# Delta-rule chunk recurrence: one key-times-state matmul for both heads, with new PSUM banks and semaphore counts

A Trainium2 kernel in raw Bass, reviewed for correctness before it was run.

## The reference

~~~python
import numpy as np
import jax
import jax.numpy as jnp
def _softmax(x, axis=-1):
    return jax.nn.softmax(x, axis=axis)
def _gelu(x):
    return jax.nn.gelu(x, approximate=True)
def _silu(x):
    return jax.nn.silu(x)
def _sigmoid(x):
    return jax.nn.sigmoid(x)
def _layernorm(x, axis=-1, eps=1e-05):
    m = jnp.mean(x, axis=axis, keepdims=True)
    v = jnp.var(x, axis=axis, keepdims=True)
    return (x - m) / jnp.sqrt(v + eps)
def _scatter_add(tgt, idx, src, axis=0):
    return tgt.at[idx].add(src)
def _segment_sum(src, seg, n):
    return jax.ops.segment_sum(src, seg, n)
kernel_name = 'mk_recurrent_d2_jaxref_r8_5a699d'
def setup_inputs(seed: int=0):
    np.random.seed(seed)
    _w = jnp.asarray
    def _L0_attn_setup():
        import math
        import jax, jax.numpy as jnp
        import numpy as np
        B, T, D = (2, 256, 256)
        NH, NKV = (32, 8)
        HD = D // NH
        key = jax.random.key(seed)
        kx, kq, kk, kv, ko = jax.random.split(key, 5)
        s = 1.0 / math.sqrt(D)
        return {'x': jax.random.normal(kx, (B, T, D), dtype=jnp.float32), 'wq': jax.random.normal(kq, (D, NH * HD), dtype=jnp.float32) * s, 'wk': jax.random.normal(kk, (D, NKV * HD), dtype=jnp.float32) * s, 'wv': jax.random.normal(kv, (D, NKV * HD), dtype=jnp.float32) * s, 'wo': jax.random.normal(ko, (NH * HD, D), dtype=jnp.float32) * s}
    _L0_attn_in = _L0_attn_setup()
    def _L0_ffn_setup():
        import jax, jax.numpy as jnp
        import numpy as np
        NUM_EXPERTS = 32
        TOP_K = 4
        HIDDEN = 256
        INTER = 96
        key = jax.random.key(seed)
        k1, k2, k3, k4 = jax.random.split(key, 4)
        hidden_states = jax.random.normal(k1, (4, 64, HIDDEN), dtype=jnp.float32)
        gate = jax.random.normal(k2, (HIDDEN, NUM_EXPERTS), dtype=jnp.float32) * 0.02
        gate_up_proj = jax.random.normal(k3, (NUM_EXPERTS, HIDDEN, 2 * INTER), dtype=jnp.float32) * 0.02
        down_proj = jax.random.normal(k4, (NUM_EXPERTS, INTER, HIDDEN), dtype=jnp.float32) * 0.02
        return {'hidden_states': hidden_states, 'gate': gate, 'gate_up_proj': gate_up_proj, 'down_proj': down_proj}
    _L0_ffn_in = _L0_ffn_setup()
    def _L1_attn_setup():
        import jax, jax.numpy as jnp
        import numpy as np
        NV, NK, DK, DV, KC = (32, 16, 128, 128, 4)
        EPS = 1e-06
        def _silu(x):
            return x * jax.nn.sigmoid(x)
        def _l2norm(x):
            return x * jax.lax.rsqrt(jnp.sum(x * x, axis=-1, keepdims=True) + EPS)
        def _gated_delta_rule(q, k, v, g, beta):
            tm = lambda x: jnp.moveaxis(x, 1, 0)
            B, T, H = (q.shape[0], q.shape[1], q.shape[2])
            S0 = jnp.zeros((B, H, q.shape[-1], v.shape[-1]), q.dtype)
            def step(S, xs):
                qt, kt, vt, gt, bt = xs
                S = S * jnp.exp(gt)[..., None, None]
                kS = jnp.einsum('bhk,bhkv->bhv', kt, S)
                S = S + bt[..., None, None] * kt[..., :, None] * (vt - kS)[..., None, :]
                o = jnp.einsum('bhk,bhkv->bhv', qt, S)
                return (S, o)
            _, o = jax.lax.scan(step, S0, (tm(q), tm(k), tm(v), tm(g), tm(beta)))
            return jnp.moveaxis(o, 0, 1)
        key = jax.random.key(seed)
        ks = jax.random.split(key, 10)
        B, T, D = (2, 512, 256)
        key_dim, value_dim = (NK * DK, NV * DV)
        conv_dim = 2 * key_dim + value_dim
        s = 0.02
        return {'hidden_states': jax.random.normal(ks[0], (B, T, D), jnp.float32), 'W_qkv': jax.random.normal(ks[1], (D, conv_dim), jnp.float32) * s, 'W_z': jax.random.normal(ks[2], (D, value_dim), jnp.float32) * s, 'W_b': jax.random.normal(ks[3], (D, NV), jnp.float32) * s, 'W_a': jax.random.normal(ks[4], (D, NV), jnp.float32) * s, 'conv_w': jax.random.normal(ks[5], (conv_dim, KC), jnp.float32) * 0.2, 'dt_bias': jnp.ones((NV,), jnp.float32), 'A_log': jnp.log(jax.random.uniform(ks[6], (NV,), jnp.float32, 0.5, 16.0)), 'norm_w': jnp.ones((DV,), jnp.float32), 'W_out': jax.random.normal(ks[7], (value_dim, D), jnp.float32) * s}
    _L1_attn_in = _L1_attn_setup()
    def _L1_ffn_setup():
        import jax, jax.numpy as jnp
        import numpy as np
        H = 256
        I = 176
        E = 8
        K = 2
        B, S = (2, 256)
        key = jax.random.key(seed)
        k0, k1, k2, k3, k4 = jax.random.split(key, 5)
        scale = 1.0 / np.sqrt(H)
        x = jax.random.normal(k0, (B, S, H), dtype=jnp.float32)
        Wr = jax.random.normal(k1, (H, E), dtype=jnp.float32) * scale
        Wg = jax.random.normal(k2, (E, H, I), dtype=jnp.float32) * scale
        Wu = jax.random.normal(k3, (E, H, I), dtype=jnp.float32) * scale
        Wd = jax.random.normal(k4, (E, I, H), dtype=jnp.float32) * (1.0 / np.sqrt(I))
        return {'x': x, 'Wr': Wr, 'Wg': Wg, 'Wu': Wu, 'Wd': Wd}
    _L1_ffn_in = _L1_ffn_setup()
    _d = {'L0_attn_x': _L0_attn_in['x'], 'L0_attn_wq': _L0_attn_in['wq'], 'L0_attn_wk': _L0_attn_in['wk'], 'L0_attn_wv': _L0_attn_in['wv'], 'L0_attn_wo': _L0_attn_in['wo'], 'L0_ffn_gate': _L0_ffn_in['gate'], 'L0_ffn_gate_up_proj': _L0_ffn_in['gate_up_proj'], 'L0_ffn_down_proj': _L0_ffn_in['down_proj'], 'L1_attn_W_qkv': _L1_attn_in['W_qkv'], 'L1_attn_W_z': _L1_attn_in['W_z'], 'L1_attn_W_b': _L1_attn_in['W_b'], 'L1_attn_W_a': _L1_attn_in['W_a'], 'L1_attn_conv_w': _L1_attn_in['conv_w'], 'L1_attn_dt_bias': _L1_attn_in['dt_bias'], 'L1_attn_A_log': _L1_attn_in['A_log'], 'L1_attn_norm_w': _L1_attn_in['norm_w'], 'L1_attn_W_out': _L1_attn_in['W_out'], 'L1_ffn_Wr': _L1_ffn_in['Wr'], 'L1_ffn_Wg': _L1_ffn_in['Wg'], 'L1_ffn_Wu': _L1_ffn_in['Wu'], 'L1_ffn_Wd': _L1_ffn_in['Wd']}
    _x0 = _d['L0_attn_x']
    _d['L0_attn_x'] = jax.random.normal(jax.random.fold_in(jax.random.key(seed), 1), (1, 1024, 256), dtype=_x0.dtype)
    del _x0
    return _d
def reference(L0_attn_x, L0_attn_wq, L0_attn_wk, L0_attn_wv, L0_attn_wo, L0_ffn_gate, L0_ffn_gate_up_proj, L0_ffn_down_proj, L1_attn_W_qkv, L1_attn_W_z, L1_attn_W_b, L1_attn_W_a, L1_attn_conv_w, L1_attn_dt_bias, L1_attn_A_log, L1_attn_norm_w, L1_attn_W_out, L1_ffn_Wr, L1_ffn_Wg, L1_ffn_Wu, L1_ffn_Wd):
    def _L0_attn_ref(x, wq, wk, wv, wo):
        import math
        import jax, jax.numpy as jnp
        import numpy as np
        B, T, D = (2, 256, 256)
        NH, NKV = (32, 8)
        HD = D // NH
        bsz, seqlen, _ = x.shape
        q = (x @ wq).reshape(bsz, seqlen, NH, HD).transpose(0, 2, 1, 3)
        k = (x @ wk).reshape(bsz, seqlen, NKV, HD).transpose(0, 2, 1, 3)
        v = (x @ wv).reshape(bsz, seqlen, NKV, HD).transpose(0, 2, 1, 3)
        rep = NH // NKV
        k = jnp.repeat(k, rep, axis=1)
        v = jnp.repeat(v, rep, axis=1)
        att = jnp.einsum('bhqd,bhkd->bhqk', q.astype(jnp.float32), k.astype(jnp.float32)) / math.sqrt(HD)
        mask = jnp.triu(jnp.ones((seqlen, seqlen), dtype=bool), k=1)
        att = jnp.where(mask[None, None, :, :], -jnp.inf, att)
        att = jax.nn.softmax(att, axis=-1)
        y = jnp.einsum('bhqk,bhkd->bhqd', att, v.astype(jnp.float32)).astype(q.dtype)
        y = y.transpose(0, 2, 1, 3).reshape(bsz, seqlen, NH * HD)
        return y @ wo
    def _L0_ffn_ref(hidden_states, gate, gate_up_proj, down_proj):
        import jax, jax.numpy as jnp
        import numpy as np
        NUM_EXPERTS = 32
        TOP_K = 4
        HIDDEN = 256
        INTER = 96
        batch_size = hidden_states.shape[0]
        x = hidden_states.reshape(-1, HIDDEN)
        num_tokens = x.shape[0]
        router_logits = jnp.einsum('TD,DE->TE', x, gate)
        routing_weights = jax.nn.softmax(router_logits.astype(jnp.float32), axis=-1)
        top_k_weights, top_k_indices = jax.lax.top_k(routing_weights, TOP_K)
        top_k_weights = top_k_weights / top_k_weights.sum(axis=-1, keepdims=True)
        top_k_weights = top_k_weights.astype(x.dtype)
        router_weights = jnp.zeros((num_tokens, NUM_EXPERTS), dtype=x.dtype)
        token_indices = jnp.broadcast_to(jnp.arange(num_tokens)[:, None], top_k_indices.shape)
        router_weights = router_weights.at[token_indices, top_k_indices].set(top_k_weights)
        gate_up = jnp.einsum('TD,EDF->TEF', x, gate_up_proj)
        g, u = jnp.split(gate_up, 2, axis=-1)
        gated = u * jax.nn.silu(g)
        next_states = jnp.einsum('TEF,EFD->TED', gated, down_proj)
        next_states = (next_states * router_weights[..., None]).sum(axis=1)
        return next_states.reshape(batch_size, -1, HIDDEN)
    def _L1_attn_ref(hidden_states, W_qkv, W_z, W_b, W_a, conv_w, dt_bias, A_log, norm_w, W_out):
        import jax, jax.numpy as jnp
        import numpy as np
        NV, NK, DK, DV, KC = (32, 16, 128, 128, 4)
        EPS = 1e-06
        def _silu(x):
            return x * jax.nn.sigmoid(x)
        def _l2norm(x):
            return x * jax.lax.rsqrt(jnp.sum(x * x, axis=-1, keepdims=True) + EPS)
        def _gated_delta_rule(q, k, v, g, beta):
            tm = lambda x: jnp.moveaxis(x, 1, 0)
            B, T, H = (q.shape[0], q.shape[1], q.shape[2])
            S0 = jnp.zeros((B, H, q.shape[-1], v.shape[-1]), q.dtype)
            def step(S, xs):
                qt, kt, vt, gt, bt = xs
                S = S * jnp.exp(gt)[..., None, None]
                kS = jnp.einsum('bhk,bhkv->bhv', kt, S)
                S = S + bt[..., None, None] * kt[..., :, None] * (vt - kS)[..., None, :]
                o = jnp.einsum('bhk,bhkv->bhv', qt, S)
                return (S, o)
            _, o = jax.lax.scan(step, S0, (tm(q), tm(k), tm(v), tm(g), tm(beta)))
            return jnp.moveaxis(o, 0, 1)
        B, T, D = hidden_states.shape
        key_dim, value_dim = (NK * DK, NV * DV)
        mixed = hidden_states @ W_qkv
        z = (hidden_states @ W_z).reshape(B, T, NV, DV)
        beta = jax.nn.sigmoid(hidden_states @ W_b)
        a = hidden_states @ W_a
        g = -jnp.exp(A_log) * jax.nn.softplus(a + dt_bias)
        xp = jnp.pad(mixed, ((0, 0), (KC - 1, 0), (0, 0)))
        conv = sum((xp[:, i:i + T, :] * conv_w[:, i] for i in range(KC)))
        mixed = _silu(conv)
        q, k, v = jnp.split(mixed, [key_dim, 2 * key_dim], axis=-1)
        q = q.reshape(B, T, NK, DK)
        k = k.reshape(B, T, NK, DK)
        v = v.reshape(B, T, NV, DV)
        rep = NV // NK
        q = jnp.repeat(q, rep, axis=2)
        k = jnp.repeat(k, rep, axis=2)
        q = _l2norm(q) * DK ** (-0.5)
        k = _l2norm(k)
        o = _gated_delta_rule(q, k, v, g, beta)
        var = jnp.mean(o * o, axis=-1, keepdims=True)
        o = o * jax.lax.rsqrt(var + 1e-06) * norm_w * _silu(z)
        return o.reshape(B, T, value_dim) @ W_out
    def _L1_ffn_ref(x, Wr, Wg, Wu, Wd):
        import jax, jax.numpy as jnp
        import numpy as np
        H = 256
        I = 176
        E = 8
        K = 2
        B, S = (2, 256)
        router_logits = jnp.einsum('bsh,he->bse', x, Wr)
        probs = jax.nn.softmax(router_logits.astype(jnp.float32), axis=-1)
        topk_w, topk_idx = jax.lax.top_k(probs, K)
        topk_w = topk_w / jnp.sum(topk_w, axis=-1, keepdims=True)
        onehot = jax.nn.one_hot(topk_idx, E, dtype=topk_w.dtype)
        combine = jnp.einsum('bsk,bske->bse', topk_w, onehot)
        g = jnp.einsum('bsh,ehi->besi', x, Wg)
        u = jnp.einsum('bsh,ehi->besi', x, Wu)
        h = jax.nn.silu(g) * u
        y = jnp.einsum('besi,eih->besh', h, Wd)
        out = jnp.einsum('bse,besh->bsh', combine.astype(x.dtype), y)
        return out
    x = L0_attn_x
    xn = _layernorm(x, axis=-1)
    s = _L0_attn_ref(xn, L0_attn_wq, L0_attn_wk, L0_attn_wv, L0_attn_wo)
    g = _silu(_L0_ffn_ref(xn, L0_ffn_gate, L0_ffn_gate_up_proj, L0_ffn_down_proj))
    x = x + s * g
    xn = _layernorm(x, axis=-1)
    s = _L1_attn_ref(xn, L1_attn_W_qkv, L1_attn_W_z, L1_attn_W_b, L1_attn_W_a, L1_attn_conv_w, L1_attn_dt_bias, L1_attn_A_log, L1_attn_norm_w, L1_attn_W_out)
    g = _silu(_L1_ffn_ref(xn, L1_ffn_Wr, L1_ffn_Wg, L1_ffn_Wu, L1_ffn_Wd))
    x = x + s * g
    return x
_drawn_inputs = setup_inputs
def setup_inputs(seed=0):
    import zlib
    import numpy as np
    out = dict(_drawn_inputs(seed))
    spreads = {'L1_attn_dt_bias': (1.0, 0.6), 'L1_attn_norm_w': (1.0, 0.6)}
    factors = {'L0_attn_wq': 8.0,
     'L0_attn_wk': 8.0,
     'L0_attn_wv': 8.0,
     'L0_attn_wo': 8.0,
     'L0_ffn_gate': 8.0,
     'L0_ffn_gate_up_proj': 8.0,
     'L0_ffn_down_proj': 8.0,
     'L1_attn_W_qkv': 4.528,
     'L1_attn_W_z': 4.567,
     'L1_attn_W_b': 8.0,
     'L1_attn_W_a': 8.0,
     'L1_attn_conv_w': 4.551,
     'L1_attn_A_log': 8.0,
     'L1_attn_W_out': 4.544,
     'L1_ffn_Wr': 5.241,
     'L1_ffn_Wg': 4.948,
     'L1_ffn_Wu': 4.63,
     'L1_ffn_Wd': 4.614}
    for name, (base, spread) in spreads.items():
        noise = np.random.default_rng([zlib.crc32(name.encode()), seed]).standard_normal(out[name].shape)
        drawn = base * np.exp(spread * noise) if base else spread * noise
        out[name] = jnp.asarray(drawn.astype(out[name].dtype))
    for name, factor in factors.items():
        out[name] = (out[name] * factor).astype(out[name].dtype)
    return out
~~~

## The kernel before

This version passed the check below.

Parts that the change does not touch are left out, as marked.

~~~python
from contextlib import ExitStack
import numpy as np
import concourse.bass as bass
from concourse import mybir
ALU = mybir.AluOpType
ACT = mybir.ActivationFunctionType
AX = mybir.AxisListType
F32 = mybir.dt.float32
BF16 = mybir.dt.bfloat16
I32 = mybir.dt.int32
P = 128
T, D = 1024, 256
NC = T // P
KT = D // P
HALF = 512
NH, NKV, HD = 32, 8, 8
REP = NH // NKV
E0, TOP0, F0 = 32, 4, 96
G0 = 4
TILES0 = G0 * F0 // P
E1, TOP1, F1 = 8, 2, 176
TILES1 = E1 * F1 // P
ESEL = 32
NV, NK, DK = 32, 16, 128
TAPS = 4
LEVELS = 7
UNITS = 2 * NC
NEG = -1e30
PAIRS = [(0, 0), (0, 1), (1, 0), (1, 1), (0, 2), (2, 0)]
QROWS = HD * len(PAIRS)
SCALE = float(HD) ** -0.5
LN_EPS = 1e-5
class Memory:
    pass
class Chain:
# ... lines 36 to 42 left out
    def link(self, instruction):
        self(instruction)
        self.wait()
def dve_layer_norm(dve, step, x, st, mv, xn, s_var, s_rstd, rstd):
    for c in range(NC):
        step(dve.bn_stats(st[:, c, :], x[:, c, :]))
# ... lines 49 to 69 left out
def dve_route(dve, step, logits, n_exp, k, rev, w, b, s_logit, s_exp, w3b, w3f):
# ... lines 71 to 92 left out
    step.link(dve.tensor_tensor(acc[:, :, 0:n_exp], pick[:, :, 0:n_exp], pr[:, :, 0:n_exp], ALU.mult))
    step.link(dve.tensor_reduce(r1[:, :], acc[:, :, 0:n_exp], AX.X, ALU.add))
    step.link(dve.reciprocal(r1[:, :], r1[:, :]))
    step.link(dve.tensor_tensor(acc[:, :, 0:n_exp], acc[:, :, 0:n_exp], col(r1), ALU.mult))
# ... lines 97 to 102 left out
def build(nc, x, w_attn, w_o, gate0, gu0, down0, w_conv, w_tap, w_z, w_out, w_ba, dt_bias, a_log, norm_w,
          router1, gu1, down1, out):
    with ExitStack() as ctx:
        m = Memory()
        def sb(name, shape, dt=F32):
            return ctx.enter_context(nc.sbuf_tensor(name, shape, dt))
        m.ps = ctx.enter_context(nc.psum_tensor("ps", [P, 8, HALF], F32))
# ... lines 110 to 123 left out
        m.yacc = sb("yacc", [P, NC, D])
        m.st = sb("bn_st", [P, NC, 6])
        m.mv = sb("bn_mv", [P, NC, 2])
        m.rstd = sb("rstd", [P, NC])
        with ExitStack() as l0:
            def sb0(name, shape, dt=F32):
                return l0.enter_context(nc.sbuf_tensor(name, shape, dt))
# ... lines 131 to 146 left out
        with ExitStack() as l1:
            m.sel1 = l1.enter_context(nc.sbuf_tensor("sel1", [P, E1 * F1], BF16))
            m.wT3 = l1.enter_context(nc.sbuf_tensor("l1_wT3", [P, T], BF16))
# ... lines 150 to 153 left out
def stage_inputs(nc, m, x, w_attn, w_o, gate0):
    with ExitStack() as ctx:
        def sb(name, shape, dt=F32):
            return ctx.enter_context(nc.sbuf_tensor(name, shape, dt))
        def sem(name):
            return ctx.enter_context(nc.semaphore(name))
        ps = m.ps
        NQ, NKC = NH * HD, NKV * HD
# ... lines 162 to 170 left out
        scratch_q = nc.dram_tensor("scratch_q", [3, NQ, T], BF16).ap()
        scratch_k = nc.dram_tensor("scratch_k", [3, NKC, T], BF16).ap()
# ... lines 173 to 242 left out
        def _(dve):
            step = Chain(dve, s_dve)
            dve.wait_ge(in_x, 16)
            dve_layer_norm(dve, step, m.x, m.st, m.mv, m.xn, s_var, s_rstd, m.rstd)
            step.wait()
            dve.memset(m.qst[:], 0.0).then_inc(s_zero, 1)
# ... lines 249 to 312 left out
def stage_moe0_and_maxima(nc, m, gu0, down0):
    PASSES = E0 // G0
    FW = G0 * F0
    SBANKS = REP * 12
    NJ = 2 * TILES0
    with ExitStack() as ctx:
        def sb(name, shape, dt=F32):
            return ctx.enter_context(nc.sbuf_tensor(name, shape, dt))
        def sem(name):
            return ctx.enter_context(nc.semaphore(name))
# ... lines 323 to 332 left out
        scratch_m = nc.dram_tensor("scratch_m", [3, NH, T], BF16).ap()
# ... lines 334 to 359 left out
        def _(pe):
            pe.sem_inc(s_gu, 1)
            pe.sem_inc(s_dn, 1)
            with pe.Fori(0, PASSES) as i:
                n_bank = 0
                order = [(hh, b) for hh in range(REP) for b in score_banks(hh)]
                def score_bank():
# ... lines 367 to 371 left out
                    mm = pe.matmul(ps[:, bank, 0:cols], m.qst[:, bass.ds(i * REP + hh, 1), qt * P:(qt + 1) * P],
                                   m.kst[:, bass.ds(i, 1), half * HALF:half * HALF + cols],
                                   start=True, stop=not diag)
                    if diag:
                        mm = pe.matmul(ps[:, bank, cols - P:cols], m.future[:], m.identb[:], start=False, stop=True)
                    mm.then_inc(s_sc, 1)
                    n_bank += 1
                pe.wait_ge(s_wgu, i * 16 + 16)
                for j in range(NJ):
# ... lines 381 to 394 left out
                    pe.matmul(ps[:, 4, :], m.sel0[0:3 * ESEL, bass.ds(i * FW + tile * P, P)], m.wT3[0:3 * ESEL, cols],
                              start=True, stop=True).then_inc(s_w, 1)
                    score_bank()
                pe.wait_ge(s_wd, i * 16 + 16)
# ... lines 399 to 428 left out
        def _(dve):
# ... lines 430 to 436 left out
            with dve.Fori(0, PASSES) as i:
# ... lines 438 to 446 left out
                def hidden(j):
# ... lines 448 to 450 left out
                    dve.scalar_tensor_tensor(out=gs[:, j % 2, :], in0=th[:, j % 2, :], scalar=1.0, in1=ps[:, 2 * (j % 2), :],
                                             op0=ALU.add, op1=ALU.mult).then_inc(s_gs, 1)
                    if j < NJ - 1:
                        maximum()
# ... lines 455 to 476 left out
                for c2 in range(NC // 2):
# ... lines 478 to 481 left out
                    dve.tensor_tensor(m.yacc[:, 2 * c2:2 * c2 + 2, :], m.yacc[:, 2 * c2:2 * c2 + 2, :],
                                      ps[:, 5 - c2 % 2, :].rearrange("p (c d) -> p c d", c=2), ALU.add).then_inc(s_y, 1)
                    maximum()
                assert n_bank == SBANKS
# ... lines 486 to 494 left out
def stage_attention(nc, m):
    with ExitStack() as ctx:
        def sb(name, shape, dt=F32):
            return ctx.enter_context(nc.sbuf_tensor(name, shape, dt))
        def sem(name):
            return ctx.enter_context(nc.semaphore(name))
# ... lines 501 to 512 left out
        UN = NC * REP
        @block.tensor
        def _(pe):
            pe.sem_inc(s_pv, 2)
            with pe.Fori(0, NKV) as i:
# ... lines 518 to 531 left out
                for kt in range(NC):
                    cols = T - kt * P
                    for h in range(REP):
# ... lines 535 to 538 left out
                        while done < cols:
                            w = min(HALF, cols - done)
                            mm = pe.matmul(ps[:, b0 + done // HALF, 0:w], m.kst[:, bass.ds(i, 1), kt * P:(kt + 1) * P],
                                           m.qst[:, bass.ds(i * REP + h, 1), kt * P + done:kt * P + done + w],
                                           start=True, stop=done > 0)
                            if done == 0:
                                mm = pe.matmul(ps[:, b0, 0:P], m.identb[:], m.future[:], start=False, stop=True)
                            done += w
                        mm.then_inc(s_sc, 1)
# ... lines 548 to 588 left out
        def _(dve):
# ... lines 590 to 603 left out
            dve.wait_ge(s_inv, 1)
            step.link(dve.scalar_tensor_tensor(out=m.yacc[:], in0=tanh_y, scalar=1.0, in1=m.yacc[:], op0=ALU.add, op1=ALU.mult))
            dve.wait_ge(s_s, 1)
            src = ps[:, 0:4, :].rearrange("p b (c d) -> p (b c) d", d=D)
            step.link(dve.scalar_tensor_tensor(out=m.yacc[:], in0=m.yacc[:], scalar=0.5, in1=src, op0=ALU.mult, op1=ALU.mult))
            step.link(dve.tensor_tensor(m.x[:], m.x[:], m.yacc[:], ALU.add))
def stage_store(nc, m, out):
    with ExitStack() as ctx:
        s_out = ctx.enter_context(nc.semaphore("out_stored"))
# ... lines 613 to 617 left out
def stage_l1_inputs(nc, m, router1, w_ba, dt_bias, a_log, norm_w, w_tap):
    with ExitStack() as ctx:
        def sb(name, shape, dt=F32):
            return ctx.enter_context(nc.sbuf_tensor("l1_" + name, shape, dt))
        def sem(name):
            return ctx.enter_context(nc.semaphore(name))
# ... lines 624 to 658 left out
        def _(pe):
# ... lines 660 to 674 left out
            gall = m.g[:, 0:NV, :].rearrange("p h c -> p (h c)")
            pe.matmul(ps[:, 6, 0:NV * NC], m.upto[:], gall, start=True, stop=True)
            pe.matmul(ps[:, 6, NV * NC:], m.after[:], gall, start=True, stop=True)
            pe.matmul(ps[:, 7, 0:NV * NC], m.ones[:], gall, start=True, stop=True).then_inc(s_gc, 1)
            pe.wait_ge(s_w3, 1)
            for c in range(NC):
# ... lines 681 to 699 left out
        def _(dve):
            step = Chain(dve, s_dve)
            dve_layer_norm(dve, step, m.x, m.st, m.mv, m.xn, s_var, s_rstd, m.rstd)
            dve.wait_ge(in_w, 96)
            step.link(dve.tensor_scalar(m.norm_w[:], nw[:], 0.5, None, ALU.mult))
# ... lines 705 to 710 left out
            step.link(dve.tensor_copy(beta, ba[:, 0:NV, :]))
            step.link(dve.tensor_tensor(za[:], ba[:, NV:, :], dtb[:].unsqueeze(2).broadcast_to(full), ALU.add))
            step.link(dve.scalar_tensor_tensor(out=sa[:], in0=za[:], scalar=-1.0, in1=za[:], op0=ALU.mult, op1=ALU.min))
            dve.sem_inc(s_ab, 1)
            dve.wait_ge(s_eab, 3)
            step.link(dve.tensor_scalar(beta, beta, 1.0, None, ALU.add))
            step.link(dve.reciprocal(beta, beta))
            step.link(dve.tensor_copy(m.beta[:, NV:, :], m.beta[:, 0:2, :]))
            step.link(dve.tensor_scalar(sa[:], ea[:], 2.0, None, ALU.add))
            step.link(dve.reciprocal(sa[:], sa[:]))
            step.link(dve.tensor_tensor(sa[:], sa[:], ea[:], ALU.mult))
            step.link(dve.tensor_tensor(s2[:], sa[:], sa[:], ALU.mult))
            step.link(dve.tensor_scalar(pol[:], s2[:], 1.0 / 15, 1.0 / 13, ALU.mult, ALU.add))
            for n in (11, 9, 7, 5, 3, 1):
                step.link(dve.tensor_tensor(pol[:], pol[:], s2[:], ALU.mult))
                step.link(dve.tensor_scalar(pol[:], pol[:], 1.0 / n, None, ALU.add))
            step.link(dve.scalar_tensor_tensor(out=pol[:], in0=pol[:], scalar=2.0, in1=sa[:], op0=ALU.mult, op1=ALU.mult))
            step.link(dve.scalar_tensor_tensor(out=pol[:], in0=za[:], scalar=0.0, in1=pol[:], op0=ALU.max, op1=ALU.add))
            step.link(dve.tensor_tensor(pol[:], pol[:], alg[:].unsqueeze(2).broadcast_to(full), ALU.mult))
            step.link(dve.tensor_scalar(g, pol[:], -1.0, -110.0, ALU.mult, ALU.max))
# ... lines 731 to 738 left out
def stage_moe1(nc, m, gu1, down1):
    with ExitStack() as ctx:
        def sb(name, shape, dt=F32):
            return ctx.enter_context(nc.sbuf_tensor("l1_" + name, shape, dt))
        def sem(name):
            return ctx.enter_context(nc.semaphore(name))
# ... lines 745 to 763 left out
        def _(pe):
            pe.sem_inc(s_gu, 1)
            pe.sem_inc(s_dn, 1)
            with pe.Fori(0, TILES1) as i:
                pe.wait_ge(s_wgu, i * 16 + 16)
                for half in range(2):
# ... lines 770 to 777 left out
                    pe.matmul(ps[:, 4 + 3 * half, :], m.sel1[0:3 * ESEL, bass.ds(i * P, P)], m.wT3[0:3 * ESEL, cols],
                              start=True, stop=True).then_inc(s_w, 1)
                pe.wait_ge(s_wd, i * 16 + 16)
                for c2 in range(NC // 2):
# ... lines 782 to 784 left out
                    for c in (2 * c2, 2 * c2 + 1):
                        mm = pe.matmul(ps[:, 5 + c2 % 2, (c % 2) * D:(c % 2 + 1) * D], hid[:, c * P:(c + 1) * P], wd[:],
                                       start=True, stop=True)
                    mm.then_inc(s_dn, 1)
        @block.scalar
# ... lines 790 to 796 left out
        def _(dve):
# ... lines 798 to 803 left out
            with dve.Fori(0, TILES1) as i:
                for half in range(2):
                    cols = slice(half * HALF, (half + 1) * HALF)
                    dve.wait_ge(s_th, i * 2 + half + 1)
                    dve.scalar_tensor_tensor(out=gs[:, half, :], in0=th[:, half, :], scalar=1.0, in1=ps[:, 2 * half, :],
                                             op0=ALU.add, op1=ALU.mult).then_inc(s_gs, 1)
                    dve.wait_ge(s_gs, i * 2 + half + 3)
                    dve.wait_ge(s_dn, i * 4 + 1)
# ... lines 812 to 816 left out
                for c2 in range(NC // 2):
                    dve.wait_ge(s_dn, i * 4 + c2 + 2)
                    dve.tensor_tensor(m.yacc[:, 2 * c2:2 * c2 + 2, :], m.yacc[:, 2 * c2:2 * c2 + 2, :],
                                      ps[:, 5 + c2 % 2, :].rearrange("p (c d) -> p c d", c=2), ALU.add).then_inc(s_y, 1)
BLK = 16
NB = P // BLK
FIRST = 4
DOUBLINGS = [(lv, e) for lv in range(FIRST, LEVELS) for e in range(2)]
ND = len(DOUBLINGS)
SUBS = 2 * BLK - 1
SUB_BANKS = [(0, (0, 1)), (1, (2, 3)), (2, (4, 5, 6)), (3, (7, 8, 9, 10, 11)), (4, (12, 13, 14))]
def stage_delta(nc, m, w_conv, w_z, w_out):
    with ExitStack() as ctx:
        def sb(name, shape, dt=F32):
            return ctx.enter_context(nc.sbuf_tensor(name, shape, dt))
        def sem(name):
            return ctx.enter_context(nc.semaphore(name))
# ... lines 834 to 840 left out
        thc = sb("tanh_conv", [P, T])
        kq = sb("kq", [P, NC, 2, P])
        sq = sb("squares", [P, 2, T])
        ss = sb("sumsq", [P, 2, NC])
# ... lines 845 to 847 left out
        NAMES = {n: i for i, n in enumerate(("a1", "a1_after", "egc_rq", "neg_egc", "etot"))}
        scal = sb("unit_scalars", [P, len(NAMES), 2, NC])
        knat = sb("k_nat", [P, NC, P])
        vnat = sb("v_nat", [P, 2, NC, P])
        gm_q = sb("gmask_Q", [P, 2, NC, P])
        e_p = sb("decay_P", [P, 2, NC, P])
# ... lines 854 to 864 left out
        xs = sb("X", [P, 2, NC, P // 2])
        st = sb("S", [P, 2, P])
        wsb = sb("W", [P, 2, 2, P])
        qs = sb("QS", [P, 2, 2, P])
        tz = sb("tanh_z", [P, 2 * P])
# ... lines 870 to 875 left out
        oT = m.xn[:].rearrange("p c d -> p (c d)").rearrange("p (e t) -> p e t", e=2)
        y = sb("y_delta", [P, NC, D])
        s_wc, s_wz, s_wo = sem("w_conv_in"), sem("w_z_in"), sem("w_out_in")
        s_pj, s_raw, s_conv, s_tc, s_cvd = (sem("projected"), sem("raw_copied"), sem("convolved"), sem("conv_tanh"),
                                            sem("conv_done"))
        s_taps, s_dconv, s_rn, s_irk = sem("taps_staged"), sem("tap_added"), sem("rsqrts_made"), sem("norms_made")
        s_sq, s_ss, s_sse, s_sc = sem("squared"), sem("sumsq_made"), sem("sumsq_eps"), sem("scalars_made")
        s_gm, s_kq, s_d, s_e, s_kk, s_u = (sem("gmask_made"), sem("kq_copied"), sem("D_made"), sem("E_made"), sem("kk_made"),
                                           sem("U_made"))
        s_u32, s_um, s_uc, s_rk, s_ch = sem("U32_copied"), sem("U32_masked"), sem("U16_made"), sem("rows_spread"), sem("chain")
        s_p0, s_p1 = sem("P_spread_0"), sem("P_spread_1")
        s_kt, s_kn, s_vn, s_qt, s_q = (sem("kv_transposed"), sem("k_nat_made"), sem("v_nat_made"), sem("P_transposed"),
                                       sem("Q_begun"))
        s_x, s_xt, s_y, s_yt, s_t, s_pt = (sem("X_made"), sem("X_taken"), sem("QX_made"), sem("QX_taken"), sem("Q_transposed"),
                                           sem("P_made"))
        s_ot, s_ote, s_op, s_ya = sem("o_transposed"), sem("oT_made"), sem("out_made"), sem("y_added")
        s_ks, s_qsm, s_r, s_w, s_wa, s_ws = (sem("KS_made"), sem("QS_made"), sem("R_made"), sem("W_made"), sem("Wa_made"),
                                             sem("Ws_made"))
        s_su, s_S, s_aw, s_qe, s_o = sem("S_update"), sem("S_made"), sem("AW_made"), sem("QS_scaled"), sem("O_made")
        s_zp, s_tz, s_zs, s_oz, s_var, s_rr, s_og = (sem("z_made"), sem("z_tanh"), sem("z_silu"), sem("oz_made"),
                                                     sem("o_var_made"), sem("o_rsqrt_made"), sem("og_made"))
        s_dve, s_pool, s_init, s_passed = sem("dve_steps"), sem("pool_steps"), sem("constants_made"), sem("pool_wait_passed")
        block = ctx.enter_context(nc.Block())
        def sc(name, e, c):
            return scal[:, NAMES[name], e, c:c + 1]
        def chunks(ap):
            return ap.rearrange("p c i -> p (c i)")
        KS_BANK, W_BANK = (0, 2), (1, 7)
        def two_banks(b):
            return ps[:, b:b + 2, :].rearrange("p b n -> p (b n)")
        def sub_columns(k):
            for bank, ks in SUB_BANKS:
                at = 0
                for q in ks:
                    if q == k:
                        return bank, at
                    at += UNITS * (BLK - 1 - q)
        @block.sync
        def _(sp):
            sp.dma_start(wc[:].rearrange("p k n -> p (k n)"), w_conv[0]).then_inc(s_wc, 16)
            sp.dma_start(wo[:].rearrange("p e n -> p (e n)"), w_out[0]).then_inc(s_wo, 16)
            with sp.Fori(0, NK) as i:
                sp.wait_ge(s_pj, i * 8 + 8)
                sp.dma_start(wc[:].rearrange("p k n -> p (k n)"), w_conv[bass.ds(i + 1, 1)].rearrange("i p n -> (i p) n")).then_inc(s_wc, 16)
                sp.wait_ge(s_zp, i * NC + 1)
                sp.dma_start(wz[:].rearrange("p k n -> p (k n)"), w_z[bass.ds(i, 1)].rearrange("i p n -> (i p) n")).then_inc(s_wz, 16)
                sp.wait_ge(s_op, i * 4 + 4)
                sp.dma_start(wo[:].rearrange("p e n -> p (e n)"), w_out[bass.ds(i, 1)].rearrange("i p n -> (i p) n")).then_inc(s_wo, 16)
        @block.tensor
        def _(pe):
            pe.sem_inc(s_zp, 1)
            def project(r, n):
                if n == 0:
                    pe.wait_ge(s_wc, r * 16 + 16)
                if n > 1:
# ... lines 931 to 935 left out
            def sum_squares(r):
                pe.wait_ge(s_sq, r * 2 + 2)
                pe.wait_ge(s_raw, r * 8 + 7)
                for n in range(2):
                    for c in range(NC):
                        mm = pe.matmul(ps[:, 6, n * NC + c:n * NC + c + 1], sq[:, n, c * P:(c + 1) * P], m.ones[:, 0:1],
                                       start=True, stop=True)
                mm.then_inc(s_ss, 1)
            def turn_outputs(i, n):
# ... lines 945 to 973 left out
            with pe.Fori(0, NK) as i:
                pe.wait_ge(s_gm, i + 1)
                for b in range(4):
                    if b == 3:
                        pe.wait_ge(s_o, i * NC + 1)
                    pe.matmul(ps[:, b, :], m.after[:], chunks(gm_q[:, b // 2, 4 * (b % 2):4 * (b % 2) + 4, :]),
                              start=True, stop=False)
                    mm = pe.matmul(ps[:, b, :], m.identb[:], m.future[:].unsqueeze(1).broadcast_to([P, 4, P]),
                                   start=False, stop=True)
                    mm.then_inc(s_d, 1)
                pe.wait_ge(s_kq, i + 1)
# ... lines 985 to 987 left out
                for b in range(4):
                    for c in (2 * b, 2 * b + 1):
                        mm = pe.matmul(ps[:, 4 + b, (c % 2) * 256:(c % 2 + 1) * 256], kq[:, c, 0, :],
                                       kq[:, c, :, :].rearrange("p a i -> p (a i)"), start=True, stop=True)
                    mm.then_inc(s_kk, 1)
                pe.wait_ge(s_e, i * 4 + 4)
# ... lines 994 to 1018 left out
                for bank, ks in SUB_BANKS:
                    for k in ks:
                        at, n = sub_columns(k)[1], BLK - 1 - k
                        mm = pe.matmul(ps[:, bank, at:at + UNITS * n], row[:, k, :], uc[:, :, k + 1:], start=True, stop=True)
                    mm.then_inc(s_rk, 1)
                for n in range(4):
# ... lines 1025 to 1031 left out
                for lv in range(FIRST, LEVELS):
                    s = 1 << lv
                    n0 = 2 * (lv - FIRST)
                    for e in range(2):
                        if lv > FIRST:
                            pe.wait_ge(s_yt, i * ND + n0 + e - 1)
                        for c in range(NC):
                            dst = ps[:, e, c * 64:(c + 1) * 64].rearrange("p (b s) -> p b s", s=s)
                            mm = pe.matmul(dst, u[:, e, c, :], gm_q[:, e, c, :].rearrange("p (b t s) -> p b t s", t=2, s=s)[:, :, 0, :],
                                           start=True, stop=True)
                        mm.then_inc(s_x, 1)
                    for e in range(2):
                        pe.wait_ge(s_xt, i * ND + n0 + e + 1)
                        if lv > FIRST:
                            pe.wait_ge(s_pt, i * ND + n0 + e - 1)
                        for c in range(NC):
                            mm = pe.matmul(ps[:, e, c * 64:(c + 1) * 64], e_p[:, e, c, :], xs[:, e, c, :], start=True, stop=True)
                        mm.then_inc(s_y, 1)
                    if lv < LEVELS - 1:
                        project(i + 1, 2 * (lv - FIRST) + 4)
                    else:
                        sum_squares(i + 1)
                    for e in range(2):
                        pe.wait_ge(s_yt, i * ND + n0 + e + 1)
                        for c in range(NC):
                            mm = pe.transpose(ps[:, 2 + 2 * e + c // 4, (c % 4) * P:(c % 4 + 1) * P], gm_q[:, e, c, :], m.ident[:])
                        mm.then_inc(s_t, 1)
                    if lv < LEVELS - 1:
                        project(i + 1, 2 * (lv - FIRST) + 5)
                pe.wait_ge(s_pt, i * ND + ND)
                for c in range(NC):
                    if c:
                        for e in range(2):
                            pe.wait_ge(s_S, i * 14 + 2 * c + e - 1)
                            pe.matmul(ps[:, KS_BANK[e], 0:P], kq[:, c, 0, :], st[:, e, :], start=True, stop=True).then_inc(s_ks, 1)
                        if c > 1:
                            pe.wait_ge(s_qe, i * 7 + c - 1)
                        pe.matmul(ps[:, 4, 0:256], kq[:, c, 1, :], st[:].rearrange("p e n -> p (e n)"),
                                  start=True, stop=True).then_inc(s_qsm, 1)
                    if c >= 4:
                        project_z(i, c, 5)
                    if c:
                        pe.wait_ge(s_wa, i * NC + c)
                    else:
                        pe.wait_ge(s_raw, i * 8 + 16)
                    for e in range(2):
                        if c:
                            pe.wait_ge(s_r, i * 14 + 2 * c + e - 1)
                        pe.matmul(ps[:, W_BANK[e], 0:P], e_p[:, e, c, :], vnat[:, e, c, :], start=True, stop=True).then_inc(s_w, 1)
                    if c < NC - 1:
                        for e in range(2):
                            pe.wait_ge(s_ws, i * 14 + 2 * c + e + 1)
                            pe.matmul(ps[:, KS_BANK[e], 0:P], knat[:, c, :], wsb[:, 1, e, :], start=True, stop=True).then_inc(s_su, 1)
                    if c:
                        pe.wait_ge(s_o, i * NC + c + 1)
                    pe.wait_ge(s_wa, i * NC + c + 1)
                    for e in range(2):
                        mm = pe.matmul(ps[:, 3, e * P:(e + 1) * P], att[:, e, c, :], wsb[:, 0, e, :], start=True, stop=True)
                    mm.then_inc(s_aw, 1)
            pe.wait_ge(s_o, NK * NC + 1)
            for n in range(4):
                turn_outputs(NK, n)
            for n in range(4):
                project_out(NK, n)
        @block.scalar
        def _(act):
            def copy_raw(r, n):
                act.wait_ge(s_pj, r * 8 + n + 1)
                if isinstance(r, int):
                    if n == 0:
                        act.wait_ge(s_init, 1)
                else:
                    act.wait_ge(s_conv, r * 4 + (n // 2) - 3)
                at = TAPS - 1 + (n % 2) * HALF
                nc.scalar.copy(raw[:, n // 2, at:at + HALF], ps[:, 6 + n % 2, :]).then_inc(s_raw, 1)
            def tanh_conv(r, t):
                act.wait_ge(s_conv, r * 4 + t + 1)
                if not (isinstance(r, int) and t == 0):
                    act.wait_ge(s_cvd, r * 4 + t)
                nc.scalar.activation(thc[:], cv[:, t, :], ACT.Tanh).then_inc(s_tc, 1)
# ... lines 1112 to 1115 left out
            def copy_kq(r):
                act.wait_ge(s_cvd, r * 4 + 2)
                for n in range(2):
                    op = nc.scalar.copy(kq[:, :, n, :], cv[:, 1 - n, :].rearrange("p (c i) -> p c i", i=P))
                op.then_inc(s_kq, 1)
            def variance(i, c):
# ... lines 1122 to 1141 left out
            with act.Fori(0, NK) as i:
# ... lines 1143 to 1146 left out
                act.wait_ge(s_kt, i * 3 + 1)
                nc.scalar.copy(chunks(knat[:]), two_banks(4)).then_inc(s_kn, 1)
                tanh_z(i, 1)
                act.wait_ge(s_u, i * 4 + 4)
# ... lines 1151 to 1177 left out
                for c in range(NC):
# ... lines 1179 to 1185 left out
                    for e in range(2):
                        act.wait_ge(s_w, i * 16 + 2 * c + e + 1)
                        if c < NC - 1:
                            act.wait_ge(s_ws, i * 14 + 2 * c + e + 1)
                        op = nc.scalar.activation(wsb[:, 0, e, :], ps[:, W_BANK[e], 0:P], ACT.Copy, scale=sc("a1", e, c))
                    op.then_inc(s_wa, 1)
                    if c >= 4:
# ... lines 1193 to 1204 left out
        def _(pool):
# ... lines 1206 to 1258 left out
            with pool.Fori(0, NK) as i:
# ... lines 1260 to 1277 left out
                passed()
                g.tensor_scalar(ro[:], var[:], 1.0 / DK, 1e-6, ALU.mult, ALU.add).then_inc(s_rr, 1)
                pool.wait_ge(s_rr, i * 2 + 3)
                g.tensor_tensor(ro[:], ro[:], m.minus_half[:, 0:1].unsqueeze(2).broadcast_to([P, NC, 2]), ALU.pow).then_inc(s_rr, 1)
# ... lines 1282 to 1285 left out
        def _(dve):
            step = Chain(dve, s_dve)
            def conv_op(r, t, k):
# ... lines 1289 to 1294 left out
                elif k < TAPS:
                    op = dve.scalar_tensor_tensor(out=cv[:, t, :], in0=raw[:, t, at:at + T], scalar=tap[:, t, at:at + 1],
                                                  in1=cv[:, t, :], op0=ALU.mult, op1=ALU.add)
                if k < TAPS - 1:
                    op.then_inc(s_dconv, 1)
# ... lines 1300 to 1302 left out
                else:
                    dve.wait_ge(s_tc, r * 4 + t + 1)
                    dve.scalar_tensor_tensor(out=cv[:, t, :], in0=thc[:], scalar=1.0, in1=cv[:, t, :],
                                             op0=ALU.add, op1=ALU.mult).then_inc(s_cvd, 1)
            def add_eps(r):
                dve.wait_ge(s_ss, r + 1)
                dve.tensor_scalar(ss[:].rearrange("p n c -> p (n c)"), ps[:, 6, 0:2 * NC], 1e-6, None, ALU.add).then_inc(s_sse, 1)
            def add_out(i, n):
                dve.wait_ge(s_op, i * 4 + n + 1)
                dve.tensor_tensor(y[:, 2 * n:2 * n + 2, :], y[:, 2 * n:2 * n + 2, :],
                                  ps[:, n % 2, :].rearrange("p (c d) -> p c d", c=2), ALU.add).then_inc(s_ya, 1)
            def silu_z(i, c):
                dve.wait_ge(s_tz, i * NC + c + 1)
                dve.wait_ge(s_oz, i * NC + c + 1)
                dve.scalar_tensor_tensor(out=zs[:, c, :], in0=tz[:], scalar=1.0, in1=ps[:, 2 + c % 2 if c < 4 else 5, 0:256],
                                         op0=ALU.add, op1=ALU.mult).then_inc(s_zs, 1)
            step.link(dve.memset(y[:], 0.0))
            dve.sem_inc(s_o, 1)
# ... lines 1321 to 1328 left out
            dve.wait_ge(s_init, 7)
            step.link(dve.tensor_reduce(eye1[:], eye[:].rearrange("p b i -> p i b"), AX.X, ALU.add))
            step.link(dve.tensor_reduce(hmask[:], bmask[:].rearrange("p (q t) -> p t q", t=2), AX.X, ALU.add))
            for t in range(4):
                for k in range(TAPS + 1):
# ... lines 1334 to 1336 left out
            with dve.Fori(0, NK) as i:
# ... lines 1338 to 1356 left out
                dve.wait_ge(s_um, i + 1)
                dve.tensor_tensor(uc[:], u32[:, :, 0, :], u32[:, :, 1, :], ALU.add).then_inc(s_uc, 1)
                dve.wait_ge(s_irk, i + 1)
                for e in range(2):
                    dve.wait_ge(s_kt, i * 3 + e + 2)
                    dve.tensor_tensor(vnat[:, e], ps[:, (6, 4)[e]:(6, 4)[e] + 2, :].rearrange("p b (c n) -> p (b c) n", n=P),
                                      irk[:].unsqueeze(2).broadcast_to([P, NC, P]), ALU.mult).then_inc(s_vn, 1)
                for n in range(4):
# ... lines 1365 to 1395 left out
                    for e in range(2):
                        dve.wait_ge(s_x, i * ND + n0 + e + 1)
                        mask = m.lmask[:, lv, :].unsqueeze(1).broadcast_to([P, NC, 64])
                        dve.tensor_tensor(xs[:, e], ps[:, e, :].rearrange("p (c n) -> p c n", c=NC), mask, ALU.mult).then_inc(s_xt, 1)
                        if e == 0:
                            more(1)
                    for e in range(2):
                        dve.wait_ge(s_y, i * ND + n0 + e + 1)
                        dst = gm_q[:, e, :, :].rearrange("p c (b t s) -> p c b t s", t=2, s=s)[:, :, :, 0, :]
                        dve.tensor_tensor(dst, dst, ps[:, e, :].rearrange("p (c b s) -> p c b s", c=NC, s=s), ALU.subtract).then_inc(s_yt, 1)
                    more(3)
                def outputs(c):
                    dve.wait_ge(s_aw, i * NC + c + 1)
                    if c == 0:
                        op = dve.tensor_scalar(o[:, c, :, :], ps[:, 3, 0:256].rearrange("p (e n) -> p e n", e=2),
                                               rs[:, 0, c:c + 1], None, ALU.mult)
                    else:
                        dve.wait_ge(s_qe, i * 7 + c)
                        for e in range(2):
                            op = dve.scalar_tensor_tensor(out=o[:, c, e, :], in0=ps[:, 3, e * P:(e + 1) * P],
                                                          scalar=rs[:, 0, c:c + 1], in1=qs[:, c % 2, e, :],
                                                          op0=ALU.mult, op1=ALU.add)
                    op.then_inc(s_o, 1)
                more(1)
                for c in range(NC):
                    if c:
                        for e in range(2):
                            dve.wait_ge(s_ks, i * 14 + 2 * c + e - 1)
                            dve.scalar_tensor_tensor(out=vnat[:, e, c, :], in0=ps[:, KS_BANK[e], 0:P],
                                                     scalar=sc("neg_egc", e, c), in1=vnat[:, e, c, :],
                                                     op0=ALU.mult, op1=ALU.add).then_inc(s_r, 1)
                    if c < NC - 1:
                        for e in range(2):
                            dve.wait_ge(s_w, i * 16 + 2 * c + e + 1)
                            dve.tensor_scalar(wsb[:, 1, e, :], ps[:, W_BANK[e], 0:P], sc("a1_after", e, c), None,
                                              ALU.mult).then_inc(s_ws, 1)
                    if c:
                        outputs(c - 1)
                    if c < NC - 1:
                        for e in range(2):
                            dve.wait_ge(s_su, i * 14 + 2 * c + e + 1)
                            if c == 0:
                                op = dve.tensor_copy(st[:, e, :], ps[:, KS_BANK[e], 0:P])
                            else:
                                op = dve.scalar_tensor_tensor(out=st[:, e, :], in0=st[:, e, :], scalar=sc("etot", e, c),
                                                              in1=ps[:, KS_BANK[e], 0:P], op0=ALU.mult, op1=ALU.add)
                            op.then_inc(s_S, 1)
                    if c == 1:
                        add_eps(i + 1)
                    if c in (0, 1, 3):
                        more(1)
                    if c >= 4:
                        silu_z(i, c)
                outputs(NC - 1)
                assert not todo
            dve.wait_ge(s_rr, NK * 2 + 2)
            dve.wait_ge(s_oz, NK * NC + NC)
            dve.tensor_tensor(og[:], og[:], ro[:].unsqueeze(3).broadcast_to([P, NC, 2, P]), ALU.mult).then_inc(s_og, 1)
            for n in range(4):
                add_out(NK, n)
            dve.wait_ge(s_tz, NK * NC + 1)
            dve.wait_ge(s_ya, NK * 4 + 5)
            step.link(dve.scalar_tensor_tensor(out=m.yacc[:], in0=zs[:], scalar=1.0, in1=m.yacc[:], op0=ALU.add, op1=ALU.mult))
            step.link(dve.scalar_tensor_tensor(out=m.yacc[:], in0=m.yacc[:], scalar=0.5, in1=y[:], op0=ALU.mult, op1=ALU.mult))
            step.link(dve.tensor_tensor(m.x[:], m.x[:], m.yacc[:], ALU.add))
def kernel(**inputs):
    import numpy as _np
    import concourse.bacc as _bacc
    from concourse import mybir as _mybir
    from concourse.bass_utils import run_bass_kernel_spmd as _run
    a = {k: _np.asarray(v) for k, v in inputs.items()}
    packed = {
        "x": a["L0_attn_x"],
# ... lines 1469 to 1488 left out
    for name, v in packed.items():
        v = _np.ascontiguousarray(v)
        arrays[f"in_{name}"] = v
        args.append(nc.dram_tensor(f"in_{name}", v.shape, _mybir.dt.from_np(v.dtype), kind="ExternalInput").ap())
    args.append(nc.dram_tensor("out_0", (1, 1024, 256), _mybir.dt.float32, kind="ExternalOutput").ap())
# ... lines 1494 to 1502 left out
~~~

## The change

In the per-chunk recurrence of `stage_delta`, both value heads share the key `kq[:, c, 0, :]`. The two 128-column key-times-state matmuls therefore become one 256-column matmul over the flattened state, as the QS matmul already does. Its result takes half of bank 0, and the state updates move to `SU_BANK = (2, 0)`, so that head 0's update has a bank apart from the KS result. `s_ks` now rises once per chunk instead of twice, and the Vector engine's waits are rescaled to match.

~~~diff
--- before.py
+++ after.py
@@ -899,9 +899,9 @@
         def sc(name, e, c):
             return scal[:, NAMES[name], e, c:c + 1]
         def chunks(ap):
             return ap.rearrange("p c i -> p (c i)")
-        KS_BANK, W_BANK = (0, 2), (1, 7)
+        SU_BANK, W_BANK = (2, 0), (1, 7)
         def two_banks(b):
             return ps[:, b:b + 2, :].rearrange("p b n -> p (b n)")
         def sub_columns(k):
             for bank, ks in SUB_BANKS:
@@ -1060,11 +1060,11 @@
                         project(i + 1, 2 * (lv - FIRST) + 5)
                 pe.wait_ge(s_pt, i * ND + ND)
                 for c in range(NC):
                     if c:
-                        for e in range(2):
-                            pe.wait_ge(s_S, i * 14 + 2 * c + e - 1)
-                            pe.matmul(ps[:, KS_BANK[e], 0:P], kq[:, c, 0, :], st[:, e, :], start=True, stop=True).then_inc(s_ks, 1)
+                        pe.wait_ge(s_S, i * 14 + 2 * c)
+                        pe.matmul(ps[:, 0, 0:2 * P], kq[:, c, 0, :], st[:].rearrange("p e n -> p (e n)"),
+                                  start=True, stop=True).then_inc(s_ks, 1)
                         if c > 1:
                             pe.wait_ge(s_qe, i * 7 + c - 1)
                         pe.matmul(ps[:, 4, 0:256], kq[:, c, 1, :], st[:].rearrange("p e n -> p (e n)"),
                                   start=True, stop=True).then_inc(s_qsm, 1)
@@ -1080,9 +1080,9 @@
                         pe.matmul(ps[:, W_BANK[e], 0:P], e_p[:, e, c, :], vnat[:, e, c, :], start=True, stop=True).then_inc(s_w, 1)
                     if c < NC - 1:
                         for e in range(2):
                             pe.wait_ge(s_ws, i * 14 + 2 * c + e + 1)
-                            pe.matmul(ps[:, KS_BANK[e], 0:P], knat[:, c, :], wsb[:, 1, e, :], start=True, stop=True).then_inc(s_su, 1)
+                            pe.matmul(ps[:, SU_BANK[e], 0:P], knat[:, c, :], wsb[:, 1, e, :], start=True, stop=True).then_inc(s_su, 1)
                     if c:
                         pe.wait_ge(s_o, i * NC + c + 1)
                     pe.wait_ge(s_wa, i * NC + c + 1)
                     for e in range(2):
@@ -1419,10 +1419,10 @@
                 more(1)
                 for c in range(NC):
                     if c:
                         for e in range(2):
-                            dve.wait_ge(s_ks, i * 14 + 2 * c + e - 1)
-                            dve.scalar_tensor_tensor(out=vnat[:, e, c, :], in0=ps[:, KS_BANK[e], 0:P],
+                            dve.wait_ge(s_ks, i * 7 + c)
+                            dve.scalar_tensor_tensor(out=vnat[:, e, c, :], in0=ps[:, 0, e * P:(e + 1) * P],
                                                      scalar=sc("neg_egc", e, c), in1=vnat[:, e, c, :],
                                                      op0=ALU.mult, op1=ALU.add).then_inc(s_r, 1)
                     if c < NC - 1:
                         for e in range(2):
@@ -1434,12 +1434,12 @@
                     if c < NC - 1:
                         for e in range(2):
                             dve.wait_ge(s_su, i * 14 + 2 * c + e + 1)
                             if c == 0:
-                                op = dve.tensor_copy(st[:, e, :], ps[:, KS_BANK[e], 0:P])
+                                op = dve.tensor_copy(st[:, e, :], ps[:, SU_BANK[e], 0:P])
                             else:
                                 op = dve.scalar_tensor_tensor(out=st[:, e, :], in0=st[:, e, :], scalar=sc("etot", e, c),
-                                                              in1=ps[:, KS_BANK[e], 0:P], op0=ALU.mult, op1=ALU.add)
+                                                              in1=ps[:, SU_BANK[e], 0:P], op0=ALU.mult, op1=ALU.add)
                             op.then_inc(s_S, 1)
                     if c == 1:
                         add_eps(i + 1)
                     if c in (0, 1, 3):
~~~

## The check

The check is the build for the chip, then a run in the instruction-level simulator with its race detector on. The run must end, and the outputs must be finite and agree with the reference within bounds. The ways it can end:

A. it passes
B. a data race: two accesses to the same memory (SBUF, PSUM or DRAM) that nothing orders, a PSUM bank conflict among them
C. a semaphore race: a wait that different increments can meet, or an increment or clear that is not ordered with a wait and can change what the wait sees
D. deadlock or hang: instructions wait on each other for ever, whether the build finds the cycle, the simulator stops, or the run times out
E. NaN or inf turns up in an output or on the way
F. wrong values: finite, but they differ from the reference by more than the check allows
G. a read of memory that was never written or still holds another tile's data, or an access out of bounds
H. the build refuses the kernel: no space, an operand or instruction that the hardware rules do not allow, or a check of the builder such as low-precision accumulation
I. the chip stops the program with an error

## The review, before the run

**Bank 0 within a chunk.** It now holds KS for both heads, then the head 1 state update.
- KS at chunk c overwrites head 1's update of chunk c-1, which DVE reads when it writes `st[:, 1, :]`. PE waits `s_S >= i*14 + 2*c`. `s_S` rises by 2 in each of chunks 0 to 6, so this value means both updates of chunk c-1 are done.
- The head 1 update at chunk c overwrites KS, which DVE reads twice and marks with `s_r`. Before W of head 1, PE waits `s_r >= i*14 + 2*c + e - 1` with e = 1, which is `i*14 + 2*c`: both KS reads are finished. The update follows in PE order.
- While DVE still reads the second half of KS, PE can only issue QS (bank 4), `project_z` (bank 5) and W of head 0 (bank 1). None is bank 0, so there is no bank collision.

**Bank 2 within a chunk.** It now holds only head 0's update. Its previous reader is the `st[:, 0, :]` update of chunk c-1, covered by the same `s_S` wait. PE may write head 1's update while DVE reads head 0's, but those are banks 0 and 2.

**Entry at c = 0.** Bank 2 is written one step earlier than before, after the first `s_ws` instead of the second. Its last content is the level-loop transposes, and `pe.wait_ge(s_pt, i * ND + ND)` covers all six consumers. The last bank 0 product is read by the subtraction that raises `s_yt`, which PE waits for before the last transposes.

**Exit to trip i+1.** The D matmuls write banks 0 to 3.
- Bank 0: the last KS, at c = 7, is released by `s_r >= i*14 + 14`.
- Bank 2: the last update, at c = 6, is released by `s_S >= i*14 + 14`, waited at c = 7.
- Banks 1 and 3 keep their `s_wa` and `s_o` waits.

**`s_ks` counts.** One increment for c = 1 to 7 gives 7 per trip. DVE waits `i*7 + c`: 1 to 7 on trip 0 and 8 to 14 on trip 1. Both heads wait for the same value, which is right because one matmul makes both halves. Only PE raises it in the code shown. The old waits had no offset, so no initial increment has to be rescaled.

**Other counts.** `s_su` still rises 14 per trip, and `s_S`, `s_r`, `s_ws` and `s_w` are unchanged.

**Deadlock.** PE at chunk c needs both states of c-1. DVE makes them from `s_su`, before it waits on `s_ks` for c. `outputs(c - 1)` needs `s_aw` from PE's previous chunk and `s_qe` from an earlier QS. PE raises both `s_su` increments before it waits on `s_o`. There is no cycle. The KS wait is later than before for head 0 only.

**State buffer `st`.** KS and QS read both heads after `s_S = 2c`. DVE overwrites `st` only after `s_su`, which PE issues after both matmuls. Safe.

**Shape and layout.** `st` is `[P, 2, P]`, flattened as `(e n)`. Head e lands at `e*P:(e+1)*P`, and DVE reads that slice. The output is 256 fp32 columns, half a bank.

**Accumulation bits.** The Trainium skill's PSUM page says a starting matmul clears the bits of the whole bank for the quadrants it writes. Every group here is a single `start=True, stop=True` matmul, with no other group open in banks 0 or 2. DVE reads only columns that the latest matmul wrote.

**Numerics.** Each output column keeps the same 128-term contraction, so values do not change.

**Least trust.** The omitted lines: a leftover `KS_BANK` would be a name error, and another `s_ks` wait would now hang. The whole PE chunk loop and DVE's KS and update code are shown. The Scalar engine's hidden prologue most likely handles QS through `s_qsm` and `s_qe`.

Chances: A 93%, B 2%, C 1%, D 1%, E 0.5%, F 1%, G 0.5%, H 1%, I 0%.

Forecast: A.

## The result

The version passed the check. It also gave the right result on a Trainium2 chip.

## An earlier try

An earlier version of this change failed with a data race:

~~~text
PsumBankConflict: PSUM bank conflict (core 0): DVE READ(ps) and the earlier PE WRITE(ps) both use PSUM bank 2, partitions 0-31, and nothing orders them: the earlier instruction is PE instruction #2848 and engine DVE is only synchronized with PE instructions through #2847. Two engines may not access one 2048-byte PSUM bank within the same 32-partition quadrant at the same time, reads included and whether or not their bytes overlap (here partitions 0-127 on PE and 0-127 on DVE): the bank is one single-ported RAM per partition and the hardware does not arbitrate. On trn2 the NEFF runs to completion and NRT reports TRAINIUM_NC_ERROR_TYPE_PSUM_COLLISION (NRT_EXEC_COMPLETED_WITH_ERR, code 1004), a colliding read can return corrupted data and a colliding Activation or DVE write is mostly dropped; measured for every pairing of a PE write, an Activation read or write and a DVE read or write in one block, clean across quadrants and across banks. Order the two with a semaphore wait, or put them on different banks. (neuron-cc's scheduler fences such pairs, in a pass concourse does not run; Tile serializes the accesses to each PSUM bank.)
[cut]
~~~

From that version to this one:

~~~diff
--- before.py
+++ after.py
@@ -894,19 +894,19 @@
         s_su, s_S, s_aw, s_qe, s_o = sem("S_update"), sem("S_made"), sem("AW_made"), sem("QS_scaled"), sem("O_made")
         s_zp, s_tz, s_zs, s_oz, s_var, s_rr, s_og = (sem("z_made"), sem("z_tanh"), sem("z_silu"), sem("oz_made"),
                                                      sem("o_var_made"), sem("o_rsqrt_made"), sem("og_made"))
         s_dve, s_pool, s_init, s_passed = sem("dve_steps"), sem("pool_steps"), sem("constants_made"), sem("pool_wait_passed")
         block = ctx.enter_context(nc.Block())
         def sc(name, e, c):
             return scal[:, NAMES[name], e, c:c + 1]
         def chunks(ap):
             return ap.rearrange("p c i -> p (c i)")
-        W_BANK = (1, 7)
+        SU_BANK, W_BANK = (2, 0), (1, 7)
         def two_banks(b):
             return ps[:, b:b + 2, :].rearrange("p b n -> p (b n)")
         def sub_columns(k):
             for bank, ks in SUB_BANKS:
                 at = 0
                 for q in ks:
                     if q == k:
                         return bank, at
                     at += UNITS * (BLK - 1 - q)
@@ -1075,19 +1075,19 @@
                     else:
                         pe.wait_ge(s_raw, i * 8 + 16)
                     for e in range(2):
                         if c:
                             pe.wait_ge(s_r, i * 14 + 2 * c + e - 1)
                         pe.matmul(ps[:, W_BANK[e], 0:P], e_p[:, e, c, :], vnat[:, e, c, :], start=True, stop=True).then_inc(s_w, 1)
                     if c < NC - 1:
                         for e in range(2):
                             pe.wait_ge(s_ws, i * 14 + 2 * c + e + 1)
-                            pe.matmul(ps[:, 2, e * P:(e + 1) * P], knat[:, c, :], wsb[:, 1, e, :], start=True, stop=True).then_inc(s_su, 1)
+                            pe.matmul(ps[:, SU_BANK[e], 0:P], knat[:, c, :], wsb[:, 1, e, :], start=True, stop=True).then_inc(s_su, 1)
                     if c:
                         pe.wait_ge(s_o, i * NC + c + 1)
                     pe.wait_ge(s_wa, i * NC + c + 1)
                     for e in range(2):
                         mm = pe.matmul(ps[:, 3, e * P:(e + 1) * P], att[:, e, c, :], wsb[:, 0, e, :], start=True, stop=True)
                     mm.then_inc(s_aw, 1)
             pe.wait_ge(s_o, NK * NC + 1)
             for n in range(4):
                 turn_outputs(NK, n)
@@ -1429,22 +1429,22 @@
                             dve.wait_ge(s_w, i * 16 + 2 * c + e + 1)
                             dve.tensor_scalar(wsb[:, 1, e, :], ps[:, W_BANK[e], 0:P], sc("a1_after", e, c), None,
                                               ALU.mult).then_inc(s_ws, 1)
                     if c:
                         outputs(c - 1)
                     if c < NC - 1:
                         for e in range(2):
                             dve.wait_ge(s_su, i * 14 + 2 * c + e + 1)
                             if c == 0:
-                                op = dve.tensor_copy(st[:, e, :], ps[:, 2, e * P:(e + 1) * P])
+                                op = dve.tensor_copy(st[:, e, :], ps[:, SU_BANK[e], 0:P])
                             else:
                                 op = dve.scalar_tensor_tensor(out=st[:, e, :], in0=st[:, e, :], scalar=sc("etot", e, c),
-                                                              in1=ps[:, 2, e * P:(e + 1) * P], op0=ALU.mult, op1=ALU.add)
+                                                              in1=ps[:, SU_BANK[e], 0:P], op0=ALU.mult, op1=ALU.add)
                             op.then_inc(s_S, 1)
                     if c == 1:
                         add_eps(i + 1)
                     if c in (0, 1, 3):
                         more(1)
                     if c >= 4:
                         silu_z(i, c)
                 outputs(NC - 1)
                 assert not todo
~~~

## Why

**What changed in the hazards.** One PE matmul now writes KS for both heads into bank 0, in columns `0:2 * P`. The two state updates go to banks 2 (head 0) and 0 (head 1). Bank 0 therefore has two tenants in each of chunks 1 to 6 (chunk 0 has no KS and chunk 7 no update).

**With DVE released to head 0's read after the first `s_su` step, and no PE wait for that read before the head 1 matmul, the two state updates cannot share a bank, and the earlier try shows this.** That try put both updates in bank 2, in columns `e * P:(e + 1) * P`, each with its own `.then_inc(s_su, 1)`. DVE starts on head 0 once `s_su` reaches `i * 14 + 2 * c + 1`, and nothing then orders its read against PE's head 1 matmul. The tool reported a DVE read and a PE write in bank 2, with DVE synchronised only one PE instruction short of the writer. That fits this pair: two adjacent PE matmuls, and a wait that covers only the first. Disjoint columns do not help, because the rule is per bank and 32-partition quadrant.

The diff from that try to this version is `SU_BANK = (2, 0)` and its uses. Now DVE reads bank 2 while PE writes bank 0. When DVE reads bank 0 for head 1, PE has no later write to either bank until it has passed another wait.

**KS needs no such split.** One matmul makes both halves, so `dve.wait_ge(s_ks, i * 7 + c)` covers the only write to bank 0 at that point. Two KS matmuls in bank 0, with DVE released after the first, would repeat the earlier try's pattern (not run).

**KS before head 1's update, in bank 0.** Ahead of W for head 1, PE waits `s_r` at `i * 14 + 2 * c + e - 1`, which is `i*14 + 2c` for e = 1. Earlier chunks gave `2(c-1)` and this chunk's two KS reads give 2. Both reads are over before the head 1 update, which follows in PE order.

**The updates before the next KS.** `pe.wait_ge(s_S, i * 14 + 2 * c)` asks for both updates of every earlier chunk. For i = 1, c = 1 it asks for 16: 14 from trip 0 and 2 from chunk 0. The old head 0 threshold, one lower, would have let the merged matmul read `st[:, 1, :]` while DVE was still making it, and write bank 0 under DVE's read (not run).

**The rescaled count.** PE raises `s_ks` for c = 1 to 7, so 7 per trip, and both heads wait for the same value. Suppose the old DVE waits had stayed. In trip 0, chunk 1, DVE's head 1 wait would ask for 2, while PE had given 1. PE's next KS stands in chunk 2. Before it, in chunk 1, PE waits `s_r >= 2` ahead of W for head 1, and that increment comes after DVE's blocked wait. This would deadlock (not run).

**The edges of a trip.** At c = 0, PE has passed `pe.wait_ge(s_pt, i * ND + ND)` before bank 2 is written, now one step earlier than in the old version. Leaving a trip, c = 7 has waited `s_r` and `s_S` at `i*14 + 14`, so the recurrence's reads of banks 0 and 2 are over before the next D matmuls. After the last trip, `pe.wait_ge(s_o, NK * NC + 1)` waits for the last `outputs`, which follows every KS read in DVE order.

**What stays open.** Banks 0 and 2 have other users whose PE code is left out: `add_out` reads `ps[:, n % 2, :]`, and `silu_z` reads bank `2 + c % 2` for c < 4. The run with the race detector on shows no conflict there, but their ordering cannot be traced line by line. No run separates the merged KS from the new banks in the passing version, and no timing is shown.

## On a chip

This version also gave the right result on a Trainium2 chip, so here the chip run adds agreement rather than an open question. The Trainium skill's PSUM page says that, near the edge of an overlap, a colliding read can be wrong without the error being raised; a chip run that raises no error therefore does not by itself show that the accesses are ordered.

## The review in hindsight

The review was right. The deciding step was "PE may write head 1's update while DVE reads head 0's, but those are banks 0 and 2". It names the very overlap that failed in the earlier try and closes it by bank rather than by address. The `s_r` argument for bank 0 and the count of 7 per trip for `s_ks` also hold.

There are gaps. "Its last content is the level-loop transposes" was stated without mentioning that the printed `silu_z` also reads bank 2 (`2 + c % 2 if c < 4`), and `add_out`, which reads banks 0 and 1, was not named either. The exit paragraph stops at the next trip's D matmuls and leaves out the tail after the loop. The `s_o` wait printed there covers it for the KS reads.

## What to carry to other kernels

When two results share a PSUM bank and each raises its own semaphore step, check whether the reader starts on the first while the writer is still due to write the second: disjoint columns do not save it. Changes to consider are one instruction that makes both results, different banks, or a reader that waits for both; with each, check also that the next write to the bank waits for the reads. When several matmuls become one, recount every wait on their semaphore, and raise the input wait to cover everything the merged instruction reads and overwrites.
